# A change to a kernel

A Trainium2 kernel in raw Bass. Each change is traced through the code before it is run; then its result is given, and at the end why.

## The inputs

From the reference program:

~~~python
kernel_name = 'mk_conv_attn_hybrid_d2_conv_nhwc512_r4_845c35'
~~~

The reference program's inputs, by name, type and shape:

~~~text
x: float32 [16, 16, 48, 128]
L0_conv_Wq: float32 [128, 128]
L0_conv_Wk: float32 [128, 128]
L0_conv_Wv: float32 [128, 128]
L0_conv_Wo: float32 [128, 128]
L0_conv_rel_pos_bias: float32 [95, 8]
L0_conv_particle_rel_pos_bias: float32 [31, 8]
L1_attn_Wq: float32 [128, 128]
L1_attn_Wk: float32 [128, 128]
L1_attn_Wv: float32 [128, 128]
L1_attn_W1: float32 [16, 256]
L1_attn_b1: float32 [16]
L1_attn_w2: float32 [16]
L1_attn_b2: float32 [1]
L1_ffn_gate_w: float32 [8, 128]
L1_ffn_w1: float32 [8, 128, 512]
L1_ffn_b1: float32 [8, 512]
L1_ffn_w2: float32 [8, 512, 128]
L1_ffn_b2: float32 [8, 128]
~~~

## The kernel

This version passes the check below. Parts that the changes do not touch are left out, as marked.

~~~python
import concourse.bass as bass
from concourse import mybir
from contextlib import ExitStack
from math import ceil
F32 = mybir.dt.float32
BF16 = mybir.dt.bfloat16
I32 = mybir.dt.int32
ALU = mybir.AluOpType
ACT = mybir.ActivationFunctionType
AX = mybir.AxisListType
P = 128
H, HD = 8, 16
HID = 16
E, F = 8, 512
# ... lines 15 to 17 left out
TICKS = 24
HALF = 384
QUERIES = 256
SLOTS = 4
def score_steps(nb_blocks):
    steps = []
    for quad in range(2):
        for lo in range(0, P * nb_blocks, QUERIES):
            for kb in range((lo + QUERIES) // P):
                q0 = max(lo, kb * P)
                steps.append((quad, lo, kb, q0, lo + QUERIES - q0))
    return steps
# ... lines 30 to 36 stand in the diff
        if 0 <= d < len(STEPS):
            return stage, d
    return None, None
AT = {t: [] for t in range(TICKS)}
# ... lines 41 to 59 stand in the diff
for _s in range(6):
# ... lines 61 to 83 stand in the diff
    units = list(MAX_AT[t])
    uses = list(AT[t])
    step = max(1, len(units) // max(1, len(uses)))
    out = []
    while units or uses:
        out += units[:step]
# ... lines 90 to 100 left out
class Pass:
# ... lines 102 to 104 left out
    def has(self, stage):
        return stage in self.stages
    def batch(self, stage):
        return self.b + (3 - STAGES.index(stage))
    def side(self, stage):
        return (self.odd + 3 - STAGES.index(stage)) % 2
# ... lines 111 to 114 left out
def positive(count):
    return not isinstance(count, int) or count > 0
def hybrid_kernel(nc, x, Wq0, Wk0, Wv0, Wo0, rel_t, rel_n, Wq1, Wk1, Wv1, W1, b1, w2, b2,
                  gate_w, ew1, eb1, ew2, eb2, out, capacity=None):
    NB, N, T, C = x.shape
    TB = T // 8
    L = N * T
# ... lines 122 to 147 left out
    with ctx:
        def sb(name, shape, dt=F32):
            return ctx.enter_context(nc.sbuf_tensor(name, shape, dt))
# ... lines 151 to 153 left out
        rows_dram = nc.dram_tensor("expert_rows", [E * CAP, ROW], F32).ap()
        ident = sb("ident", [P, P])
        group_avg = sb("group_avg", [P, P])
        mask8 = sb("mask8", [P, 8])
# ... lines 158 to 165 stand in the diff
        token_ids = sb("token_ids", [P, TB], I32)
        ids_int = sb("ids_int", [P, 40], I32)
        wq0, wk0, wv0, wo0 = (sb(n_, [P, P]) for n_ in ("wq0", "wk0", "wv0", "wo0"))
# ... lines 169 to 177 left out
        xT = sb("xT", [P, L])
        gn_stats = sb("gn_stats", [P, 2, 6])
        gn_mv = sb("gn_mv", [P, 2])
        gn_small = sb("gn_small", [P, 8])
        xnT = sb("xnT", [P, L])
        qk_parts = sb("qk_parts_sb", [P, 2, 3, L], BF16)
        q_max = sb("q_max", [112, H, L], BF16)
# ... lines 185 to 192 stand in the diff
        k_parts = sb("k_parts", [99, H, L], BF16)
        v_aug = sb("v_aug", [P, 2, TB, H, 32])
        probs0 = sb("probs0", [P, 3, 4, QUERIES])
        headsT_raw = sb("headsT_raw", [P, 2, L])
        head_scale = sb("head_scale", [P, 2 * H])
        heads = sb("heads", [P, TB, P])
        headsT = sb("headsT", [P, L])
# ... lines 200 to 206 stand in the diff
        b_rep = sb("b_rep", [P, 2, L])
        v1 = sb("v1", [P, 2, TB, P])
        hidden = sb("hidden", [P, SLOTS, 4, L])
# ... lines 210 to 219 left out
        chosen = sb("chosen", [P, TB, E], BF16)
# ... lines 221 to 223 left out
        logits = ctx.enter_context(nc.psum_tensor("logits", [P, 2, 512], F32))
        av_bank = ctx.enter_context(nc.psum_tensor("av_bank", [P, 512], F32))
# ... lines 226 to 238 left out
        xn_ready = sem("xn_ready")
        parts_ready = sem("parts_ready")
        parts_stored = sem("parts_stored")
        max_loaded = [sem(f"max_loaded_{quad}") for quad in range(2)]
        max_done = sem("max_done")
        max_parts_ready = sem("max_parts_ready")
        score_loaded = [sem(f"score_loaded_{quad}") for quad in range(2)]
        max_rows_loaded = sem("max_rows_loaded")
# ... lines 247 to 265 left out
        ring_read = sem("ring_read")
# ... lines 267 to 313 left out
        def expert_loads(sp):
            sp.wait_ge(rows_sent, 16 + 192 * NB)
            sp.sem_inc(sp_passed, 1)
            def body(pair, e0):
                for r in range(2):
# ... lines 319 to 327 left out
                    sp.dma_start(down_b[r], eb2[ex, :].unsqueeze(0).to_broadcast([P, P])).then_inc(expert_in[r], 16)
# ... lines 329 to 337 left out
            for r in range(2):
                sp.wait_ge(chunk_added[r], 48 * E * CHUNKS // 2)
        def expert_products(pe):
            mm = nc.tensor.matmul
            def body(pair, e0):
                def transpose_rows(n):
# ... lines 344 to 350 left out
                    last.then_inc(rowsT_filled, 1)
# ... lines 352 to 361 left out
                def down(n):
# ... lines 363 to 370 left out
                    last.then_inc(down_filled, 1)
# ... lines 372 to 394 left out
        def expert_vector(dve):
            v = nc.vector
            def body(pair, e0):
# ... lines 398 to 403 left out
                def weigh(n):
# ... lines 405 to 426 left out
                    v.memset(gn_small[:, 6:7], 0.0).then_inc(chunk_ready, 1)
# ... lines 428 to 456 left out
        def _(sp):
            def load_x(c):
                for tb in range(TB):
                    sp.dma_start(x_in[:, tb, :], x[c, :, 8 * tb:8 * tb + 8, :]).then_inc(x_loaded, 16)
# ... lines 461 to 484 left out
            for j in range(3):
                sp.dma_start(k_parts[96 + j:97 + j, :, :], q_parts[96:97, :, :]).then_inc(copies_in, 16)
            sp.wait_ge(copies_in, 16 * 21)
            sp.sem_inc(x2_stored, 16)
            def store_block(ps, stage, s):
                b = ps.batch(stage)
                sp.wait_ge(ring_read, ps.number((stage, "attended", s)) + 1)
# ... lines 492 to 507 left out
            def load_scores(c, quad):
                if positive(count := (c - 1) * 48 + 24 * (quad + 1)):
                    sp.wait_ge(scores_filled, count)
                    sp.sem_inc(sp_passed, 1)
                load_parts(c, quad, q_parts, 0, (0, 0, 1, 1, 0, 2), score_loaded[quad])
                load_parts(c, quad, k_parts, 1, (0, 1, 0, 1, 2, 0), score_loaded[quad])
# ... lines 514 to 520 stand in the diff
                for t in range(TICKS):
                    if ps.has("max"):
                        c = ps.batch("max")
# ... lines 524 to 532 stand in the diff
                        if t == 0 and positive(count := c * 2):
# ... lines 534 to 540 stand in the diff
                              .then_inc(parts_stored, 16)
                            sp.wait_ge(parts_stored, c * 16 + 16)
                            sp.sem_inc(sp_passed, 1)
                            load_max(c, 0)
                    if ps.has("end") and t == 4:
                        store_block(ps, "end", 5)
# ... lines 547 to 557 left out
        @block.gpsimd
        def _(pool):
            g = nc.gpsimd
# ... lines 561 to 567 stand in the diff
            def select(tile_, op, fill, base, pattern, cm):
                g.affine_select(out=tile_, in_=tile_, compare_op=op, fill=fill, base=base, pattern=pattern,
                                channel_multiplier=cm)
                pool.drain()
            select(ident[:], ALU.not_equal, 1.0, 0, [[-1, P]], 1)
# ... lines 573 to 580 left out
            select(mask8[:], ALU.is_ge, 0.0, 15, [[16, 8]], -1)
            for q in range(3):
                v = onehot_k[32 * q:32 * q + 32, :].rearrange("p (n t) -> p n t", t=8)
                select(v, ALU.not_equal, 1.0, 0, [[0, 16], [1, 8]], -1)
            pool.drain()
            for q in range(3):
# ... lines 587 to 594 stand in the diff
                   [[0, TB], [1, 16], [0, 8]], 1)
            g.memset(v_aug[:, :, :, :, 16:17], 1.0)
            g.iota(ids_int[:, 0:16], pattern=[[-8, 16]], base=0, channel_multiplier=1)
            g.iota(ids_int[:, 16:16 + TB], pattern=[[8, TB]], base=0, channel_multiplier=1)
            g.iota(ids_int[:, 24:32], pattern=[[1, E]], base=0, channel_multiplier=0)
            g.iota(ids_int[:, 32:40], pattern=[[-1, E]], base=E, channel_multiplier=0)
# ... lines 601 to 604 left out
            pool.dma_start(rows_dram.rearrange("(a p) c -> p a c", p=P),
                           clear_row.unsqueeze(1).to_broadcast([P, E * CAP // P, ROW])).then_inc(rows_sent, 16)
# ... lines 607 to 615 left out
            def sums(ps, q):
                b, side = ps.batch("add"), ps.side("add")
# ... lines 618 to 623 left out
                for o in range(3):
                    last = g.tensor_scalar(hidden[:, q % SLOTS, o, :], b_rep[:, side], 1.0,
                                           a_cols[:, side, a_col(q, o):a_col(q, o) + 1], ALU.mult, ALU.add)
                last.then_inc(sums_ready, 1)
            def body(ps):
                for t in range(TICKS):
                    if ps.has("add"):
# ... lines 631 to 638 stand in the diff
                            pool.wait_ge(ring_read, ps.number(("pre", ("q", "k")[w], 1)) + 1)
                            pool.sem_inc(pool_passed, 1)
                            g.tensor_copy(qk_parts[:, w, 1, :], qk_rest[w])
                            pool.drain()
                            g.tensor_tensor(qk_parts[:, w, 2, :], qk_rest[w], qk_parts[:, w, 1, :],
                                            ALU.subtract).then_inc(parts_ready, 1)
                    if ps.has("end") and t >= 16:
# ... lines 646 to 651 left out
                        for m in range(3 * (t - 16) // 2, 3 * (t - 15) // 2):
                            tb, k = divmod(m, 2)
# ... lines 654 to 659 left out
        def _(act):
# ... lines 661 to 671 left out
            def exp_scores(c, d, pair):
                n_ = STEPS[d][4]
# ... lines 674 to 684 left out
            def body(ps):
                for t in range(TICKS):
# ... lines 687 to 690 left out
                    if ps.has("add"):
                        b, side = ps.batch("add"), ps.side("add")
                        act.wait_ge(sums_ready, b * 24 + (t + 1))
                        s.activation(hidden[:, t % SLOTS, 0:3, :], hidden[:, t % SLOTS, 0:3, :], ACT.Tanh)
                    if ps.has("end") and t == 1:
                        exp_logits(ps.batch("end"), 5)
                    if ps.has("add") and t >= 5 and t % 4 == 1:
                        exp_logits(ps.batch("add"), t // 4 - 1)
                    if ps.has("add"):
# ... lines 700 to 706 stand in the diff
            expert_gelu(act)
        @block.tensor
        def _(pe):
            mm = nc.tensor.matmul
# ... lines 711 to 722 left out
            def fill_scores(c, d, pair):
                quad, lo, kb, q0, n_ = STEPS[d]
                if d == 0 and pair == 0 and not positive(c):
                    pe.wait_ge(copies_in, 16 * 21)
# ... lines 727 to 733 stand in the diff
                bank = scores[:, pair].rearrange("p (j l) -> p j l", j=2)
# ... lines 735 to 741 stand in the diff
                quad, lo, kb, q0, n_ = STEPS[d]
                pe.wait_ge(scores_read, c * 48 + (2 * d + 2))
                group = sum(g < d for g in LAST_OF_GROUP)
                if kb == 0:
                    if positive(count := c * 6 + group):
                        pe.wait_ge(av_copied, count)
                for g in range(4):
                    last = mm(av_bank[32 * g:32 * g + 32, q0 - lo:q0 - lo + n_], v_aug[:, side, kb, 4 * quad + g, :],
                              probs0[:, d % 3, g, 0:n_], start=(kb == 0), stop=(d in LAST_OF_GROUP),
                              skip_group_check=True)
                last.then_inc(av_done, 1)
            def add_logits(b, q):
                k = q % 4
                pe.wait_ge(tanh_done, b * 24 + (q + 1))
                if k == 0:
                    if positive(count := b * 6 + q // 4):
                        pe.wait_ge(probs1_ready, count)
                for half in range(2):
                    for g in range(4):
                        last = mm(logits[32 * g:32 * g + 32, half, 0:HALF], w2_shifted[:, k, :],
                                  hidden[:, q % SLOTS, g, HALF * half:HALF * half + HALF], start=(k == 0), stop=(k == 3))
                last.then_inc(logits_added, 1)
            def fill(ps, use):
# ... lines 765 to 767 left out
                def after(name_, i_):
                    pe.wait_ge(ring_read, ps.number((stage, name_, i_)) + 1)
# ... lines 770 to 776 left out
                elif name in ("q", "k", "v"):
                    pe.wait_ge(xn_ready, c + 1)
# ... lines 779 to 805 left out
                if positive(count := ps.number(use) - (RING - 1)):
                    pe.wait_ge(ring_read, count)
                cols = slice(HALF * i, HALF * i + HALF) if isinstance(i, int) else None
                last = None
                if name in ("xT", "headsT", "x1T", "normT"):
                    src = {"xT": x_in, "headsT": heads, "x1T": x1n, "normT": rows}[name]
                    for j in range(3):
                        last = nc.tensor.transpose(bank[:, P * j:P * j + P], src[:, 3 * i + j, 0:P], ident[:])
                elif name == "group_mean":
                    last = mm(bank[:, 0:1], group_avg[:], gn_mv[:, 0:1], start=True, stop=True)
                elif name == "group_var":
                    last = mm(bank[:, 0:1], group_avg[:], gn_small[:, 2:3], start=True, stop=True)
                elif name in ("q", "k"):
                    last = mm(bank[:, 0:HALF], (wq0 if name == "q" else wk0)[:], xnT[:, cols], start=True, stop=True)
                elif name in ("v", "V"):
                    src, w = (xnT, wv0) if name == "v" else (x1nT, wv1T)
                    for j in range(3):
                        tb = 3 * i + j
                        last = mm(bank[:, P * j:P * j + P], src[:, P * tb:P * tb + P], w[:], start=True, stop=True)
                elif name == "max":
                    h, n_, qb, lo, keys, part = MAX_UNITS[i]
                    for j in range(n_):
                        last = mm(bank[:, keys * j:keys * j + keys], q_max[:, h + j, P * qb:P * qb + P],
                                  k_max[:, h + j, lo:lo + keys], start=True, stop=True)
                elif name == "maxT":
                    last = nc.tensor.transpose(bank[0:4 * TB, 0:P], neg_max[:, i].rearrange("p h q -> p (h q)"), ident[:])
                elif name == "heads":
                    for j in range(2):
                        for quad in range(2):
                            last = nc.tensor.transpose(bank[:, P * (2 * j + quad):P * (2 * j + quad) + P],
                                                       headsT_raw[:, quad, P * (2 * i + j):P * (2 * i + j) + P], ident[:])
                elif name == "project":
                    for j in range(3):
                        tb = 3 * i + j
                        last = mm(bank[:, P * j:P * j + P], headsT[:, P * tb:P * tb + P], wo0[:], start=True, stop=True)
                elif name in ("A", "B"):
                    last = mm(bank[:, 0:HALF], (map_a if name == "A" else map_b)[:], x1nT[:, cols],
                              start=True, stop=True)
                elif name == "probsT":
                    for j in range(3):
                        kb = 3 * i[1] + j
                        last = nc.tensor.transpose(bank[:, P * j:P * j + P], probs1[:, P * kb:P * kb + P], ident[:])
                elif name == "attended":
                    for kb in range(TB):
                        last = mm(bank[:, 0:P], probs1T[:, P * kb:P * kb + P], v1[:, ps.side(stage), kb, :],
                                  start=(kb == 0), stop=(kb == TB - 1))
                elif name == "gate":
                    for tb in range(TB):
# ... lines 854 to 866 stand in the diff
                last.then_inc(ring_filled, 1)
# ... lines 868 to 901 stand in the diff
        def _(dve):
            v = nc.vector
            def rsqrt_seed(y, var):
                v.tensor_scalar(y.bitcast(I32), var.bitcast(I32), -0.5, float(0x5F3759DF), ALU.mult, ALU.add)
            def rsqrt_step(y, var, tmp):
                v.scalar_tensor_tensor(tmp, y, -0.5, y, ALU.mult, ALU.mult)
                dve.drain()
                v.tensor_tensor(tmp, tmp, var, ALU.mult)
# ... lines 910 to 915 stand in the diff
            dve.drain()
            v.tensor_tensor(xT[0:96, 0:64 * H], xnT[0:96, 0:64 * H], tn_hi.rearrange("p w h -> p (w h)"), ALU.subtract)
            dve.drain()
            v.tensor_copy(tn_mid, xT[0:96, 0:64 * H].rearrange("p (w h) -> p w h", h=H))
            dve.drain()
            v.tensor_tensor(tn_lo, xT[0:96, 0:64 * H].rearrange("p (w h) -> p w h", h=H), tn_mid, ALU.subtract)
# ... lines 922 to 932 left out
            v.memset(gn_small[:, 0:1], 0.0).then_inc(setup_dve, 1)
# ... lines 934 to 945 left out
            v.memset(gn_small[:, 0:1], 0.0).then_inc(setup_dve, 1)
# ... lines 947 to 950 left out
            v.memset(gn_small[:, 0:1], 0.0).then_inc(setup_dve, 1)
            def norm_stats(which, src, tb):
                v.bn_stats(ln_stats[:, which, tb, :], src)
# ... lines 954 to 963 stand in the diff
                    rsqrt_step(y, var, tmp)
            def normed(which, src, dst, tb):
                return v.tensor_scalar(dst[:, tb, 0:P], src[:, tb, :], ln_mv[:, which, tb, 0:1],
                                       ln_small[:, which, 1, tb:tb + 1], ALU.subtract, ALU.mult)
            def read(ps, use):
                stage, name, i = use
# ... lines 970 to 974 left out
                dve.wait_ge(ring_filled, ps.number(use) + 1)
                if name == "xT":
                    v.tensor_copy(xT[:, cols], bank[:, 0:HALF])
                    v.bn_stats(gn_stats[:, i, :], bank[:, 0:HALF]).then_inc(ring_read, 1)
# ... lines 979 to 981 left out
                elif name == "group_mean":
                    v.tensor_copy(gn_small[:, 0:1], bank[:, 0:1]).then_inc(ring_read, 1)
                    dve.drain()
                    v.tensor_tensor(gn_small[:, 1:2], gn_mv[:, 0:1], gn_small[:, 0:1], ALU.subtract)
                    dve.drain()
# ... lines 987 to 993 stand in the diff
                        if positive(count := c * 16):
                            dve.wait_ge(parts_stored, count)
                        if positive(count := c * 2):
                            dve.wait_ge(parts_ready, count)
                    v.tensor_scalar(qk_parts[:, w, 0, cols], bank[:, 0:HALF], scale, None, ALU.mult)
                    dve.drain()
                    last = v.scalar_tensor_tensor(qk_rest[w][:, cols], bank[:, 0:HALF], scale, qk_parts[:, w, 0, cols],
                                                  ALU.mult, ALU.subtract)
                    last.then_inc(ring_read, 1)
                elif name == "v":
                    if positive(count := (c - 1) * 24):
                        dve.wait_ge(av_done, count)
                    v.tensor_copy(v_aug[:, ps.side(stage), 3 * i:3 * i + 3, :, 0:HD],
                                  bank[:, 0:HALF].rearrange("p (b h d) -> p b h d", b=3, d=HD)).then_inc(ring_read, 1)
                elif name == "max":
                    h, n_, qb, lo, keys, part = MAX_UNITS[i]
                    v.tensor_reduce(max_halves[:, h:h + n_, part], bank[:, 0:n_ * keys].rearrange("p (h k) -> p h k", h=n_),
                                    AX.X, ALU.max, negate=True).then_inc(ring_read, 1)
                    if i % QUAD_UNITS == QUAD_UNITS - 1:
                        quad = i // QUAD_UNITS
                        halves = max_halves[:, 4 * quad:4 * quad + 4]
                        dve.drain()
                        v.tensor_copy(neg_max[:, quad, :, 0:4], halves[:, :, 0:4])
                        v.tensor_reduce(neg_max[:, quad, :, 4:6], halves[:, :, 4:8].rearrange("p h (q a) -> p h q a", a=2),
                                        AX.X, ALU.min)
# ... lines 1019 to 1036 stand in the diff
                    dve.drain()
                    v.tensor_tensor(heads[:, 2 * i:2 * i + 2, :].rearrange("p b (h d) -> p (b h) d", d=HD),
                                    by_head[:, :, 0:HD], head_scale[:].unsqueeze(2).to_broadcast([P, 2 * H, HD]),
                                    ALU.mult).then_inc(ring_read, 1)
                elif name in ("headsT", "x1T", "normT"):
                    dst = {"headsT": headsT, "x1T": x1nT, "normT": x2nT}[name]
                    v.tensor_copy(dst[:, cols], bank[:, 0:HALF]).then_inc(ring_read, 1)
                elif name == "project":
# ... lines 1045 to 1047 left out
                    v.tensor_tensor(x1_, bank[:, 0:HALF].rearrange("p (b c) -> p b c", b=3), x1_, ALU.add) \
                     .then_inc(ring_read, 1)
                elif name == "A":
                    v.tensor_tensor(a_masked.rearrange("p (o i) -> p o i", i=8),
                                    bank[:, 0:HALF].rearrange("p (o i) -> p o i", i=8),
                                    mask8[:].unsqueeze(1).to_broadcast([P, HALF // 8, 8]), ALU.mult) \
                     .then_inc(ring_read, 1)
                    dve.drain()
                    last = v.tensor_reduce(a_cols[:, ps.side(stage), 48 * i:48 * i + 48],
                                           a_masked.rearrange("p (o i) -> p o i", i=8), AX.X, ALU.add)
                    if i == 1:
                        last.then_inc(ab_ready, 1)
                elif name == "B":
# ... lines 1061 to 1063 left out
                    v.tensor_scalar(b_rep[:, ps.side(stage), cols], bank[:, 0:HALF], b1_col[:], None, ALU.add) \
                     .then_inc(ring_read, 1)
                elif name == "V":
                    v.tensor_copy(v1[:, ps.side(stage), 3 * i:3 * i + 3, :],
                                  bank[:, 0:HALF].rearrange("p (b c) -> p b c", b=3)).then_inc(ring_read, 1)
                elif name == "probsT":
                    s_, half = i
                    v.tensor_copy(probs1T[:, HALF * half:HALF * half + HALF], bank[:, 0:HALF]).then_inc(ring_read, 1)
                elif name == "attended":
# ... lines 1073 to 1076 left out
                    v.scalar_tensor_tensor(x2[:, i, :], bank[:, 0:P], row_scale[:, i % 2:i % 2 + 1],
                                           x1[:, ps.side(stage), i, :], ALU.mult, ALU.add).then_inc(ring_read, 1)
                    dve.drain()
                    norm_stats(1, x2[:, i, :], i)
                elif name == "gate":
# ... lines 1082 to 1084 left out
                    v.tensor_tensor(rt[:, 0], g_, rs[:, 0, 0, :].unsqueeze(2).to_broadcast([P, TB, E]),
                                    ALU.subtract).then_inc(ring_read, 1)
                elif name == "position":
                    n_ = TB * E
                    v.tensor_tensor(rt[:, 7], bank[:, 0:n_].rearrange("p (b e) -> p b e", e=E), over_b(counts[:]), ALU.add)
                    dve.drain()
                    v.tensor_tensor(counts[:], counts[:], bank[:, n_:n_ + E], ALU.add).then_inc(ring_read, 1)
# ... lines 1092 to 1110 left out
            def take_best(k):
# ... lines 1112 to 1119 left out
                else:
                    v.tensor_tensor(chosen[:], first, second, ALU.add).then_inc(chosen_ready, 1)
# ... lines 1122 to 1133 left out
            def write_tags():
                dve.drain()
                v.tensor_scalar(rs[:, 8], rs[:, 6], float(CAP), float(NOWHERE), ALU.is_ge, ALU.mult)
                v.scalar_tensor_tensor(rs[:, 9], rs[:, 7], float(CAP), rs[:, 6], ALU.mult, ALU.add)
                v.tensor_tensor(rows[:, :, 129], rs[:, 3, 0, :], rs[:, 5, 1, :], ALU.mult)
# ... lines 1139 to 1144 stand in the diff
            v.tensor_scalar(rt[:, 0:2, :, :].rearrange("p a b e -> p (a b e)")[:, 0:16], ids_int[:, 0:16], 0.0, None,
                            ALU.is_ge)
            v.tensor_scalar(rs[:, 0, 0, :], ids_int[:, 16:16 + TB], -40.0, None, ALU.add)
# ... lines 1148 to 1155 left out
            def body(ps):
                for t in range(TICKS):
                    parts = tick_order(t)
                    stage, d = score_step(t, VALUES_AT + 1)
                    if ps.has(stage) and d in LAST_OF_GROUP:
                        c = ps.batch(stage)
                        quad, lo = STEPS[d][:2]
                        dve.wait_ge(av_done, c * 24 + (d + 1))
                        v.tensor_copy(headsT_raw[:, quad, lo:lo + QUERIES], av_bank[:, 0:QUERIES]) \
# ... lines 1165 to 1171 stand in the diff
                                read(ps, use)
                        if t % 4 == 0 and slot == 1 and ps.has(stage) and blk >= 0:
                            c = ps.batch(stage)
                            if blk == 0 and not positive(c):
                                dve.wait_ge(rows_sent, 16)
                            dve.wait_ge(logits_added, c * 24 + 4 * (blk + 1))
                            if positive(count := c * 6 + blk):
                                dve.wait_ge(probs1_ready, count)
                            v.tensor_reduce(logit_bias[:, 0:1], logits[:, :, 0:HALF], AX.XY, ALU.max, negate=True)
# ... lines 1181 to 1241 stand in the diff
            passes(dve, body)
            expert_vector(dve)
_INS = ['x', 'L0_conv_Wq', 'L0_conv_Wk', 'L0_conv_Wv', 'L0_conv_Wo', 'L0_conv_rel_pos_bias',
# ... lines 1245 to 1261 left out
~~~

## The check

Each version is built for the chip and then run in the instruction-level simulator with its race detector on. The run must end, and the outputs must be finite and agree with the reference within bounds. A version can fail by a data race, a semaphore race, a deadlock, NaN or inf, wrong values, a read of memory that it has not written, or a refusal by the build. The simulator fills memory that was never written with NaN and refuses most reads of bytes that still belong to an earlier tile.

## Change 1, to the kernel above

~~~diff
--- before.py
+++ after.py
@@ -30,7 +30,7 @@
 STEPS = score_steps(6)
 LAST_OF_GROUP = [d for d, s in enumerate(STEPS) if d + 1 == len(STEPS) or STEPS[d + 1][:2] != s[:2]]
 STAGES = ("pre", "max", "mid", "add", "end")
-FILL_AT, EXP_AT, VALUES_AT = 36, 37, 38
+FILL_AT, EXP_AT, VALUES_AT = 34, 35, 36
 def score_step(t, first):
     for stage in ("max", "mid"):
         d = TICKS * STAGES.index(stage) + t - first
@@ -41,19 +41,19 @@
 AT[1] += [("pre", "xT", 0)]
 AT[2] += [("pre", "xT", 1)]
 AT[3] += [("pre", "group_mean", 0)]
-AT[6] += [("pre", "group_var", 0)]
-AT[8] += [("pre", "q", 0), ("pre", "q", 1)]
+AT[4] += [("pre", "group_var", 0)]
+AT[9] += [("pre", "q", 0), ("pre", "q", 1)]
 AT[13] += [("pre", "k", 0), ("pre", "k", 1)]
-AT[14] += [("pre", "v", 0), ("pre", "v", 1)]
-AT[9] += [("max", "maxT", 0)]
-AT[22] += [("max", "maxT", 1)]
-AT[5] += [("mid", "heads", 0)]
-AT[9] += [("mid", "heads", 1)]
-AT[15] += [("mid", "heads", 2)]
-AT[10] += [("mid", "headsT", 0)]
-AT[11] += [("mid", "project", 0)]
-AT[16] += [("mid", "headsT", 1)]
-AT[17] += [("mid", "project", 1)]
+AT[15] += [("pre", "v", 0), ("pre", "v", 1)]
+AT[8] += [("max", "maxT", 0)]
+AT[20] += [("max", "maxT", 1)]
+AT[3] += [("mid", "heads", 0)]
+AT[7] += [("mid", "heads", 1)]
+AT[13] += [("mid", "heads", 2)]
+AT[9] += [("mid", "headsT", 0)]
+AT[10] += [("mid", "project", 0)]
+AT[14] += [("mid", "headsT", 1)]
+AT[15] += [("mid", "project", 1)]
 AT[20] += [("mid", "x1T", 0), ("mid", "x1T", 1)]
 AT[21] += [("mid", "B", 0), ("mid", "B", 1), ("mid", "A", 0), ("mid", "A", 1)]
 AT[22] += [("mid", "V", 0), ("mid", "V", 1)]
@@ -61,23 +61,25 @@
     _stage, _at = ("add", 4 * _s) if _s < 5 else ("end", -4)
     AT[_at + 6] += [(_stage, "probsT", (_s, 0)), (_stage, "probsT", (_s, 1))]
     AT[_at + 7] += [(_stage, "attended", _s)]
-AT[6] += [("end", "normT", 0), ("end", "normT", 1)]
-AT[7] += [("end", "gate", 0)]
-AT[11] += [("end", "position", 0)]
+AT[7] += [("end", "normT", 0), ("end", "normT", 1)]
+AT[8] += [("end", "gate", 0)]
+AT[12] += [("end", "position", 0)]
 MAX_PARTS = [(0, 0, P, 2), (1, 0, 2 * P, 2), (2, 0, 3 * P, 1), (3, 0, 4 * P, 1), (4, 0, 320, 1), (4, 320, 320, 1),
              (5, 0, HALF, 1), (5, HALF, HALF, 1)]
 MAX_UNITS = [(h, n, qb, lo, keys, part) for quad in range(2) for part, (qb, lo, keys, n) in enumerate(MAX_PARTS)
              for h in range(4 * quad, 4 * quad + 4, n)]
 QUAD_UNITS = len(MAX_UNITS) // 2
-MAX_COUNTS = [(("pre", 22), 1), (("pre", 23), 4), (("max", 0), 5), (("max", 1), 5), (("max", 2), 3), (("max", 3), 4),
-              (("max", 5), 3), (("max", 6), 3),
-              (("max", 9), 1), (("max", 10), 2), (("max", 11), 1), (("max", 13), 2), (("max", 14), 4), (("max", 15), 4), (("max", 16), 3),
-              (("max", 17), 5), (("max", 18), 1), (("max", 19), 2), (("max", 20), 2), (("max", 21), 1)]
+MAX_COUNTS = [(("pre", 22), 3), (("pre", 23), 5), (("max", 0), 4), (("max", 1), 4), (("max", 2), 3), (("max", 3), 3),
+              (("max", 4), 2), (("max", 5), 3), (("max", 6), 1),
+              (("max", 7), 1), (("max", 8), 3), (("max", 9), 3), (("max", 10), 1), (("max", 11), 3), (("max", 12), 3),
+              (("max", 13), 1), (("max", 14), 2), (("max", 15), 2), (("max", 16), 1), (("max", 17), 4), (("max", 18), 2),
+              (("max", 19), 2)]
 assert sum(n for _, n in MAX_COUNTS) == len(MAX_UNITS)
 MAX_AT = {t: [] for t in range(TICKS)}
 for (_stage, _t), _n in MAX_COUNTS:
     _first = sum(len(units) for units in MAX_AT.values())
     MAX_AT[_t] += [(_stage, "max", _u) for _u in range(_first, _first + _n)]
+NORM_AT = ((4, 3), (5, 0), (5, 2), (6, 0))
 RING = 3
 PARTS = 4
 def tick_order(t):
@@ -158,8 +160,8 @@
         onehot_k = sb("onehot_k", [96, P], BF16)
         bias_q = sb("bias_q", [96, H, L], BF16)
         before_lt = sb("before_lt", [P, P], BF16)
-        before_le = sb("before_le", [P, P], BF16)
-        before_mid = sb("before_mid", [P, P], BF16)
+        before_same = sb("before_same", [P, P], BF16)
+        same = sb("same", [P, P], BF16)
         ones_bf = sb("ones_bf", [P, P], BF16)
         expert_ids = sb("expert_ids", [P, E])
         tie_rank = sb("tie_rank", [P, E])
@@ -185,8 +187,7 @@
         k_max = sb("k_max", [112, H, L], BF16)
         neg_max = sb("neg_max", [P, 2, 4, TB])
         max_halves = sb("max_halves", [P, H, len(MAX_PARTS)])
-        max_rest = sb("max_rest", [4 * TB, P])
-        max_parts = sb("max_parts", [4 * TB, 2, 3, P], BF16)
+        max_parts = sb("max_parts", [4 * TB, 2, 2, P], BF16)
         qk_rest = [xT[:], x_in[:].rearrange("p b c -> p (b c)")]
         a_masked = xnT[:, 0:HALF]
         q_parts = sb("q_parts", [99, H, L], BF16)
@@ -200,7 +201,7 @@
         x1 = sb("x1", [P, 2, TB, P])
         ln_stats = sb("ln_stats", [P, 2, TB, 6])
         ln_mv = sb("ln_mv", [P, 2, TB, 2])
-        ln_small = sb("ln_small", [P, 2, 3, TB])
+        ln_small = sb("ln_small", [P, 2, 3, TB + 1])
         x1n = heads
         x1nT = headsT
         a_cols = sb("a_cols", [P, 2, L // 8])
@@ -514,7 +515,7 @@
             def load_max_rows(c, quad):
                 sp.wait_ge(max_parts_ready, c * 2 + (quad + 1))
                 sp.sem_inc(sp_passed, 1)
-                for j in range(3):
+                for j in range(2):
                     sp.dma_start(q_parts[96 + j:97 + j, 4 * quad:4 * quad + 4, :], max_parts[:, quad, j, :]) \
                       .then_inc(max_rows_loaded, 16)
             def body(ps):
@@ -524,9 +525,9 @@
                         if t == 2:
                             load_max(c, 1)
                             load_scores(c, 0)
-                        if t == 14:
+                        if t == 13:
                             load_scores(c, 1)
-                        if t in (11, 23):
+                        if t in (8, 20):
                             load_max_rows(c, t // 12)
                     if ps.has("pre"):
                         c = ps.batch("pre")
@@ -534,7 +535,7 @@
                             sp.wait_ge(parts_ready, count)
                             sp.sem_inc(sp_passed, 1)
                             load_x(c)
-                        if t == 17:
+                        if t == 18:
                             sp.wait_ge(parts_ready, c * 2 + 2)
                             sp.sem_inc(sp_passed, 1)
                             sp.dma_start(parts_dram[c].rearrange("w p j l -> p w j l"), qk_parts[:, :, :, :]) \
@@ -561,7 +562,7 @@
             for tile_ in (ident[:], group_avg[:], mask8[:], onehot_k[:], hot_t, hot_n, v_aug[:]):
                 g.memset(tile_, 0.0)
                 pool.drain()
-            for tile_, v in ((before_lt[:], 1.0), (before_le[:], 1.0), (before_mid[:], 1.0), (ones_bf[:], 1.0),
+            for tile_, v in ((before_lt[:], 1.0), (before_same[:], 1.0), (same[:], 1.0), (ones_bf[:], 1.0),
                              (q_parts[96:99, :, :], 1.0), (neg_max[:], 0.0), (w2_shifted[:], 0.0), (counts[:], 0.0), (clear_row, 0.0)):
                 g.memset(tile_, v)
                 pool.drain()
@@ -587,8 +588,11 @@
                 v = onehot_k[32 * q:32 * q + 32, :].rearrange("p (n t) -> p n t", t=8)
                 select(v, ALU.not_equal, 1.0, 8, [[1, 16], [0, 8]], -1)
             select(before_lt[:].rearrange("p (n t) -> p n t", t=8), ALU.is_ge, 0.0, -1, [[8, 16], [0, 8]], -1)
-            select(before_le[:].rearrange("p (n t) -> p n t", t=8), ALU.is_ge, 0.0, 7, [[8, 16], [0, 8]], -1)
-            select(before_mid[:], ALU.is_ge, 0.0, -1, [[1, P]], -1)
+            for tile_ in (same, before_same):
+                v = tile_[:].rearrange("p (n t) -> p n t", t=8)
+                select(v, ALU.is_ge, 0.0, 7, [[8, 16], [0, 8]], -1)
+                select(v, ALU.is_ge, 0.0, 0, [[-8, 16], [0, 8]], 1)
+            select(before_same[:], ALU.is_ge, 0.0, -1, [[1, P]], -1)
             select(hot_t.rearrange("p (b n t) -> p b n t", n=16, t=8), ALU.not_equal, 1.0, -47,
                    [[8, TB], [0, 16], [1, 8]], 1)
             select(hot_n.rearrange("p (b n t) -> p b n t", n=16, t=8), ALU.not_equal, 1.0, -15,
@@ -631,8 +635,8 @@
                         sums(ps, t)
                     if ps.has("pre"):
                         c = ps.batch("pre")
-                        w = t - 15
-                        if t in (15, 16):
+                        w = t - 16
+                        if t in (16, 17):
                             if positive(count := c * 16):
                                 pool.wait_ge(parts_stored, count)
                                 pool.sem_inc(pool_passed, 1)
@@ -700,7 +704,7 @@
                         col = a_col(t, 3)
                         s.activation(hidden[:, t % SLOTS, 3, :], b_rep[:, side], ACT.Tanh,
                                      bias=a_cols[:, side, col:col + 1]).then_inc(tanh_done, 1)
-                    if ps.has("end") and t == 8:
+                    if ps.has("end") and t == 9:
                         act.wait_ge(ring_read, ps.number(("end", "gate", 0)) + 1)
                         s.activation(rt[:, 1, :, :], rt[:, 0, :, :], ACT.Exp).then_inc(gate_exp, 1)
             passes(act, body)
@@ -727,7 +731,7 @@
                     pe.wait_ge(setup_pool, 1)
                 if STEPS[d][1:3] == (0, 0) and pair == 0:
                     pe.wait_ge(score_loaded[quad], c * 192 + 192)
-                    pe.wait_ge(max_rows_loaded, c * 96 + 48 * (quad + 1))
+                    pe.wait_ge(max_rows_loaded, c * 64 + 32 * (quad + 1))
                 if positive(count := c * 48 + (2 * d + pair - 1)):
                     pe.wait_ge(scores_read, count)
                 h = 4 * quad + 2 * pair
@@ -735,7 +739,7 @@
                 mm(bank[:, :, 0:n_], onehot_k[:], bias_q[:, h:h + 2, q0 - P * kb:q0 - P * kb + n_],
                    start=True, stop=False, skip_group_check=True)
                 for j in range(2):
-                    last = mm(bank[:, j, 0:n_], k_parts[0:99, h + j, P * kb:P * kb + P], q_parts[0:99, h + j, q0:q0 + n_],
+                    last = mm(bank[:, j, 0:n_], k_parts[0:98, h + j, P * kb:P * kb + P], q_parts[0:98, h + j, q0:q0 + n_],
                               start=False, stop=True, skip_group_check=True)
                 last.then_inc(scores_filled, 1)
             def weigh_values(c, side, d):
@@ -854,13 +858,16 @@
                         last = mm(bank[:, E * tb:E * tb + E], x2nT[:, P * tb:P * tb + P], gateT[:], start=True, stop=True)
                 elif name == "position":
                     n_ = TB * E
-                    mm(bank[:, 0:n_], before_mid[:], chosen[:].rearrange("p b e -> p (b e)"), start=True, stop=False,
+                    mm(bank[:, 0:n_], before_same[:], chosen[:].rearrange("p b e -> p (b e)"), start=True, stop=False,
                        skip_group_check=True)
-                    for tb in range(TB):
-                        for other in range(TB):
-                            if other != tb:
-                                mm(bank[:, E * tb:E * tb + E], (before_le if other < tb else before_lt)[:],
-                                   chosen[:, other, :], start=False, stop=False, skip_group_check=True)
+                    for other in range(TB):
+                        mm(bank[:, 0:n_], before_lt[:], chosen[:, other, :].unsqueeze(1).to_broadcast([P, TB, E]),
+                           start=False, stop=False, skip_group_check=True)
+                    for other in range(TB - 1):
+                        later = TB - 1 - other
+                        mm(bank[:, n_ - E * later:n_], same[:],
+                           chosen[:, other, :].unsqueeze(1).to_broadcast([P, later, E]),
+                           start=False, stop=False, skip_group_check=True)
                     for tb in range(TB):
                         last = mm(bank[:, n_:n_ + E], ones_bf[:], chosen[:, tb, :], start=False, stop=(tb == TB - 1),
                                   skip_group_check=True)
@@ -868,34 +875,21 @@
             def body(ps):
                 for t in range(TICKS):
                     parts = tick_order(t)
-                    if ps.has("end") and t == 0:
-                        add_logits(ps.batch("end"), TICKS - 1)
-                    if ps.has("add") and t % 4 == 2:
-                        add_logits(ps.batch("add"), t - 2)
-                    if ps.has("add") and t > 0 and t % 4 in (3, 0):
-                        add_logits(ps.batch("add"), t - 1)
-                    for use in parts[0]:
-                        if ps.has(use[0]):
-                            fill(ps, use)
-                    stage, d = score_step(t, FILL_AT)
-                    if ps.has(stage):
-                        fill_scores(ps.batch(stage), d, 0)
-                    for use in parts[1]:
-                        if ps.has(use[0]):
-                            fill(ps, use)
-                    if ps.has("add") and t % 4 == 2:
-                        add_logits(ps.batch("add"), t - 1)
-                    if ps.has(stage):
-                        fill_scores(ps.batch(stage), d, 1)
-                    for use in parts[2]:
-                        if ps.has(use[0]):
-                            fill(ps, use)
-                    stage, d = score_step(t, VALUES_AT)
-                    if ps.has(stage):
-                        weigh_values(ps.batch(stage), ps.side(stage), d)
-                    for use in parts[3]:
-                        if ps.has(use[0]):
-                            fill(ps, use)
+                    fill_stage, step = score_step(t, FILL_AT)
+                    values_stage, weighed = score_step(t, VALUES_AT)
+                    stage, q = ("add", t - 1) if t else ("end", TICKS - 1)
+                    for slot in range(PARTS):
+                        if slot == 0 and q % 4 and ps.has(stage):
+                            add_logits(ps.batch(stage), q)
+                        for use in parts[slot]:
+                            if ps.has(use[0]):
+                                fill(ps, use)
+                        if slot < 2 and ps.has(fill_stage):
+                            fill_scores(ps.batch(fill_stage), step, slot)
+                        if slot == 2 and q % 4 == 0 and ps.has(stage):
+                            add_logits(ps.batch(stage), q)
+                        if slot == 2 and ps.has(values_stage):
+                            weigh_values(ps.batch(values_stage), ps.side(values_stage), weighed)
             passes(pe, body)
             expert_products(pe)
         @block.vector
@@ -910,6 +904,7 @@
                 dve.drain()
                 v.scalar_tensor_tensor(y, tmp, 1.5, y, ALU.add, ALU.mult)
             v.memset(xnT[0:96, 0:64 * H], 0.0).then_inc(setup_dve, 1)
+            v.memset(ln_mv[:], 1.0)
             dve.wait_ge(tables_in, 16 * 8)
             dve.wait_ge(made, 1)
             v.tensor_copy(tn_hi, xnT[0:96, 0:64 * H].rearrange("p (w h) -> p w h", h=H))
@@ -954,10 +949,11 @@
                 dve.drain()
                 v.bn_aggr(ln_mv[:, which, tb, :], ln_stats[:, which, tb, :])
             def norm_scale(which, k):
-                var, y, tmp = (ln_small[:, which, r, :] for r in range(3))
+                n_ = TB + which
+                var, y, tmp = (ln_small[:, which, r, 0:n_] for r in range(3))
                 dve.drain()
                 if k == 0:
-                    v.tensor_scalar(var, ln_mv[:, which, :, 1], 1e-5, None, ALU.add)
+                    v.tensor_scalar(var[:, 0:TB], ln_mv[:, which, :, 1], 1e-5, None, ALU.add)
                     dve.drain()
                     rsqrt_seed(y, var)
                 else:
@@ -987,7 +983,7 @@
                     v.scalar_tensor_tensor(gn_small[:, 2:3], gn_small[:, 1:2], gn_small[:, 1:2], gn_mv[:, 1:2],
                                            ALU.mult, ALU.add).then_inc(var_ready, 1)
                 elif name == "group_var":
-                    v.tensor_scalar(gn_small[:, 3:4], bank[:, 0:1], 1e-5, None, ALU.add).then_inc(ring_read, 1)
+                    v.tensor_scalar(ln_small[:, 1, 0, TB:TB + 1], bank[:, 0:1], 1e-5, None, ALU.add).then_inc(ring_read, 1)
                 elif name in ("q", "k"):
                     w, scale = (0, HD ** -0.5) if name == "q" else (1, 1.0)
                     if i == 0:
@@ -1019,18 +1015,15 @@
                         dve.drain()
                         v.memset(gn_small[:, 6:7], 0.0).then_inc(max_done, 1)
                 elif name == "maxT":
-                    if positive(count := (c - 1) * 96 + 48 * (i + 1)):
+                    if positive(count := (c - 1) * 64 + 32 * (i + 1)):
                         dve.wait_ge(max_rows_loaded, count)
                     n_ = 4 * TB
                     v.tensor_copy(max_parts[:, i, 0, :], bank[0:n_, 0:P])
                     dve.drain()
-                    v.tensor_tensor(max_rest[:], bank[0:n_, 0:P], max_parts[:, i, 0, :], ALU.subtract) \
+                    v.tensor_tensor(max_parts[:, i, 1, :], bank[0:n_, 0:P], max_parts[:, i, 0, :], ALU.subtract) \
                      .then_inc(ring_read, 1)
                     dve.drain()
-                    v.tensor_copy(max_parts[:, i, 1, :], max_rest[:])
-                    dve.drain()
-                    v.tensor_tensor(max_parts[:, i, 2, :], max_rest[:], max_parts[:, i, 1, :], ALU.subtract) \
-                     .then_inc(max_parts_ready, 1)
+                    v.memset(gn_small[:, 7:8], 0.0).then_inc(max_parts_ready, 1)
                 elif name == "heads":
                     by_head = bank[:, 0:4 * P].rearrange("p (h d) -> p h d", d=32)
                     v.reciprocal(head_scale[:], by_head[:, :, HD])
@@ -1139,6 +1132,7 @@
                 v.tensor_tensor(rows[:, :, 131], rs[:, 3, 1, :], rs[:, 5, 1, :], ALU.mult)
                 v.tensor_copy(rows[:, :, 130], rs[:, 7, 0, :])
                 v.tensor_copy(rows[:, :, 128].bitcast(I32), token_ids[:])
+            def write_slots():
                 dve.drain()
                 v.tensor_tensor(slots[:], rs[:, 8], rs[:, 9], ALU.add).then_inc(slots_ready, 1)
                 v.tensor_scalar(token_ids[:], token_ids[:], float(L), None, ALU.add)
@@ -1165,7 +1159,7 @@
                          .then_inc(av_copied, 1)
                     stage, blk = ("add", t // 4 - 1) if t else ("end", 5)
                     x1_ = x1[:, ps.side("mid")]
-                    half = slice(0, 3) if t == 13 else slice(3, 6)
+                    half = slice(0, 3) if t < 15 else slice(3, 6)
                     for slot in range(PARTS):
                         for use in parts[slot]:
                             if ps.has(use[0]):
@@ -1181,61 +1175,58 @@
                             dve.drain()
                             v.tensor_scalar(logit_bias[:, 1:2], logit_bias[:, 0:1], b2_col[:], b2_col[:], ALU.subtract,
                                             ALU.add).then_inc(max1_ready, 1)
-                        if ps.has("pre") and t == 7:
+                        if ps.has("pre") or ps.has("end"):
+                            if (t, slot) in NORM_AT:
+                                norm_scale(1, NORM_AT.index((t, slot)))
+                        if ps.has("pre") and t == 7 and slot == 1:
                             dve.drain()
-                            if slot == 0:
-                                rsqrt_seed(gn_small[:, 4:5], gn_small[:, 3:4])
-                                dve.drain()
-                            if slot < 3:
-                                rsqrt_step(gn_small[:, 4:5], gn_small[:, 3:4], gn_small[:, 5:6])
-                            else:
-                                v.tensor_scalar(xnT[:], xT[:], gn_small[:, 0:1], gn_small[:, 4:5], ALU.subtract, ALU.mult) \
-                                 .then_inc(xn_ready, 1)
+                            v.tensor_scalar(xnT[:], xT[:], gn_small[:, 0:1], ln_small[:, 1, 1, TB:TB + 1], ALU.subtract,
+                                            ALU.mult).then_inc(xn_ready, 1)
                         if ps.has("end"):
                             c = ps.batch("end")
-                            if t == 4:
-                                norm_scale(1, slot)
-                            if t == 5 and slot < 2:
-                                if slot == 0:
+                            if t == 6 and slot in (1, 3):
+                                if slot == 1:
                                     dve.drain()
                                     dve.wait_ge(rows_sent, 16 + c * 192)
-                                for tb in range(3 * slot, 3 * slot + 3):
+                                for tb in range(3 * (slot // 2), 3 * (slot // 2) + 3):
                                     last = normed(1, x2, rows, tb)
-                                if slot == 1:
+                                if slot == 3:
                                     last.then_inc(x2n_ready, 1)
-                            if t == 9 and slot == 0:
+                            if t == 10 and slot == 0:
                                 gate_probs(c)
-                            if t == 9 and slot == 1:
+                            if t == 10 and slot == 1:
                                 mark_best(0)
-                            if t == 9 and slot == 2:
+                            if t == 10 and slot == 2:
                                 take_best(0)
-                            if t == 10 and slot == 0:
+                            if t == 10 and slot == 3:
                                 mark_best(1)
-                            if t == 10 and slot == 1:
+                            if t == 11 and slot == 0:
                                 take_best(1)
-                            if t == 12 and slot == 0:
+                            if t == 12 and slot == 3:
                                 place()
-                            if t == 12 and slot == 1:
+                            if t == 13 and slot == 0:
                                 place_sums()
-                            if t == 12 and slot == 2:
+                            if t == 13 and slot == 2:
                                 write_tags()
+                            if t == 14 and slot == 0:
+                                write_slots()
                         if ps.has("mid"):
-                            if t in (13, 18) and slot == 0:
+                            if t in (11, 16) and slot == 3:
                                 dve.drain()
                                 for tb in range(half.start, half.stop):
                                     v.bn_stats(ln_stats[:, 0, tb, :], x1_[:, tb, :])
-                            if t in (13, 18) and slot == 1:
+                            if t == 12 and slot == 3 or t == 17 and slot == 1:
                                 dve.drain()
                                 for tb in range(half.start, half.stop):
                                     v.bn_aggr(ln_mv[:, 0, tb, :], ln_stats[:, 0, tb, :])
-                            if t == 18 and slot >= 2:
+                            if t == 17 and slot >= 2:
                                 norm_scale(0, slot - 2)
-                            if t == 19 and slot < 2:
-                                norm_scale(0, slot + 2)
-                            if t == 19 and slot >= 2:
-                                if slot == 2:
+                            if t == 18 and slot in (1, 3):
+                                norm_scale(0, 2 + slot // 2)
+                            if t == 19 and slot in (1, 3):
+                                if slot == 1:
                                     dve.drain()
-                                for tb in range(3 * (slot - 2), 3 * (slot - 2) + 3):
+                                for tb in range(3 * (slot // 2), 3 * (slot // 2) + 3):
                                     last = normed(0, x1_, x1n, tb)
                                 if slot == 3:
                                     last.then_inc(x1n_ready, 1)
~~~

### Trace

1. The hunks, in order.
 - FILL/EXP/VALUES_AT drop by 2.
 - The AT ticks of group_var, q, v, maxT, heads, headsT, project, normT, gate and position move.
 - MAX_COUNTS is rewritten and NORM_AT is added.
 - `before_le`/`before_mid` become `before_same`/`same`.
 - `max_rest` goes and `max_parts` has 2 parts. `ln_small` gains a column.
 - The SP row loads (2 instead of 3), load_scores, store and Pool split move in time.
 - ACT's gate exp moves to t=9. The waits on max_rows_loaded become 64/32.
 - The score contraction is 98 rows. The position matmuls are rewritten.
 - The PE body becomes a slot loop.
 - DVE gets a `ln_mv` memset, a merged rsqrt, a new maxT, `write_slots`, and new ticks for the norms and routing.

2. Score timetable. STEPS has 2+4+6=12 per quad, 24 in all. With 34, the fill of d runs at max tick d+10: d=0 at 10, d=12 at 22, d=23 at mid tick 9. Exp is one tick later and values two. DVE copies groups d=1,5,11,13,17,23 at 14, 18, 0, 2, 6, 12. `heads` i needs columns 256i of both quads, so groups d=13, 17, 23. Heads sit at 3, 7, 13, each one tick after its copy. The av_copied wait inside fill lies in omitted lines. DVE overwrites quad 0 columns 0:256 of `headsT_raw` at tick 14. Their reader, heads 0, was awaited by DVE through ring_filled at tick 3. This holds.

3. MAX_COUNTS. Pre 3+5=8; then 4,4,3,3,2,3,1 gives 28 at tick 6; then 1,3,3,1,3,3,1,2,2,1,4,2,2 gives 56 at tick 19. QUAD_UNITS = 2+2+6*4 = 28, total 56, so the assert holds. maxT 0 at 8 follows quad 0, and maxT 1 at 20 follows quad 1. load_max(c,1) at t=2 precedes unit 28 at 7. load_max(c,0) at pre 18 precedes tick 22.

4. max_rows_loaded. Two DMAs give 32 per quad and 64 per batch. PE waits `c * 64 + 32 * (quad + 1)`: for c=0, 32 then 64; for c=1, 96 then 128. Can quad 1's increments fill quad 0's wait? Quad 1's loads need max_parts_ready 2c+2, hence maxT 1 on PE at tick 20, behind PE's own wait at tick 10. No. DVE's reuse wait `(c - 1) * 64 + 32 * (i + 1)` for c=1, i=0 is 32, which is quad 0's loads of batch 0. It matches.

5. Overwriting q_parts. load_scores(c,1) at t=13 waits scores_filled (c-1)*48+48, whose last fill is at mid tick 9. SP is not held by anything later. Its row load at 20 comes behind that wait. Quad 0's old fills ended at tick 21 of the previous pass, and load_scores(c,0) at t=2 waits for them.

6. maxT parts. DVE writes part 0, drains, then writes bank minus part 0 straight to bf16. That has one PSUM input, which is legal. It drains, then a memset of `gn_small[:, 7:8]` carries the increment; the tile has 8 columns. Is the lost third part a value error? The row adds the same shift to every key of a query, so softmax cancels it. Row 98 is dropped on both operands (`0:98`), so its 1.0 fill does no harm.

7. PE's add_logits. q = t-1: t=1 gives q=0, t=4 gives 3, t=5 gives 4, t=0 gives 23 for "end". DVE at t=4 slot 1 wants logits_added 4, and PE issues q=3 in slot 0 of t=4 after ACT's tick 3. Can q=4 at t=5 slot 2 deadlock? It waits probs1_ready b*6+1, from ACT's exp_logits at t=5, fed by DVE t=4 slot 1. ACT's exp at t=5 uses scores filled at t=4. No cycle. q=0 at t=1 waits b*6, produced by ACT's end exp at t=1, fed by DVE t=0 and PE q=23 at slot 0 of t=0. Also acyclic. That wait also covers the DVE and ACT reads of the logits banks before start=True.

8. Merged rsqrt. Who writes `ln_small[:, 1, 0, TB]`? group_var's read at tick 4, before (4,3), since reads precede the norm call in each slot. Who writes `ln_mv[:, 1, :, 1]` before any attended? The new memset to 1.0, so no NaN. k=0 seeds and k=1..3 make three steps; the old group path also made three. A pass with "end" but no "pre" reuses an old finite column. End's attended 5 is at tick 3, before; the next batch's attended 0 at tick 7 comes after `normed` at t=6. Drains stand before t=6 slot 1 and t=7 slot 1. xnT is ready at 7 and q is at 9.

9. LayerNorm 0. Project 0 at 10, stats at 11, aggregate at 12. Project 1 at 15, stats at 16, aggregate at 17 slot 1. k=0,1 at 17 slots 2,3; `2 + slot // 2` gives 2 and 3 at 18. normed at 19 covers tb 0..2 and 3..5, and x1T is at 20. `half` is 0:3 for t 11,12 and 3:6 for 16,17. headsT 1 at 14 has read `heads` before the alias x1n is written.

10. Routing. normed at 6, normT 7, gate 8, ACT 9, gate_probs 10, chosen_ready 11, position 12, place at 12 slot 3, tags 13, slots 14, Pool from 16. rs[:, 8] and rs[:, 9] have no printed writer between tags and slots, and write_slots drains first. token_ids is copied before it is advanced.

11. Position masks. before_lt: p < 8n. same: 8n ≤ p ≤ 8n+7. before_same: same and p < j. For other=tb, before_same+before_lt equals the old before_mid. For other<tb, before_lt+same equals before_le. For other>tb, only before_lt. Columns for other=0: later=5, 8:48; for other=4: later=1, 40:48. The first matmul clears the bank bits, and counts at 48:56 then overwrite and accumulate. The moving operand is [P,6,8] with step 0 against a flat output of 48. Element counts match; the Trainium skill does not say that a repeated moving read is barred. All other users of the old names are unseen.

12. Pre path. q at 9, k at 13, Pool splits at 16 and 17 behind ring_read, SP stores at 18 on parts_ready 2c+2. v at 15 waits av_done (c-1)*24, met at mid tick 11. SBUF shrinks by about 1 KiB.

13. Weighing up: no fault is found. The riskiest new access is the seven-column rsqrt reading `ln_mv` before any attended, closed by `v.memset(ln_mv[:], 1.0)`. Some doubt remains over the mixed-rank broadcast operand and the omitted waits. The forecast is a pass.

Verdict before the run: it passes the check (chance of passing: 83 in 100).

### Result

The version passed the check. It also gave the right result on a Trainium2 chip.

## Why change 1 passed

A near version read memory that it had not written, or went out of bounds:

~~~text
RuntimeError: Attempt to read data for sbuf tensor ln_mv (id: 53) accessed memory that's uninitialized
~~~

From that version to this one:

~~~diff
--- before.py
+++ after.py
@@ -80,4 +80,5 @@
     _first = sum(len(units) for units in MAX_AT.values())
     MAX_AT[_t] += [(_stage, "max", _u) for _u in range(_first, _first + _n)]
+NORM_AT = ((4, 3), (5, 0), (5, 2), (6, 0))
 RING = 3
 PARTS = 4
@@ -904,4 +905,5 @@
                 v.scalar_tensor_tensor(y, tmp, 1.5, y, ALU.add, ALU.mult)
             v.memset(xnT[0:96, 0:64 * H], 0.0).then_inc(setup_dve, 1)
+            v.memset(ln_mv[:], 1.0)
             dve.wait_ge(tables_in, 16 * 8)
             dve.wait_ge(made, 1)
@@ -1175,7 +1177,8 @@
                                             ALU.add).then_inc(max1_ready, 1)
                         if ps.has("pre") or ps.has("end"):
-                            if t in (4, 5) and slot in (1, 3):
-                                norm_scale(1, 2 * (t - 4) + slot // 2)
+                            if (t, slot) in NORM_AT:
+                                norm_scale(1, NORM_AT.index((t, slot)))
                         if ps.has("pre") and t == 7 and slot == 1:
+                            dve.drain()
                             v.tensor_scalar(xnT[:], xT[:], gn_small[:, 0:1], ln_small[:, 1, 1, TB:TB + 1], ALU.subtract,
                                             ALU.mult).then_inc(xn_ready, 1)
~~~

The riskiest point is the merged reciprocal square root. `norm_scale(1, ...)` used to run only under `ps.has("end")`, after all six `attended` reads had filled `ln_mv[:, 1]` through `norm_stats`. It now also runs under `ps.has("pre") or ps.has("end")`, so that the group variance in column TB of `ln_small` shares the work.

A batch meets "pre" before its "add" and "end" stages. At the first "pre" tick 4 slot 3, `v.tensor_scalar(var[:, 0:TB], ln_mv[:, which, :, 1], 1e-5, None, ALU.add)` therefore reads six variances that no `attended` has produced. `v.memset(ln_mv[:], 1.0)` supplies them. The drains in the setup code and at the head of `norm_scale` stand between that write and the read.

The near version made the same kind of early call, at (4, 1), without the memset. Its message names `ln_mv` as uninitialized, which fits this read. The deciding rule, that unwritten memory may as a rule not be read, comes from the check's terms and the message.

The six filler results are not consumed: `normed(1, ...)` stays under "end", by which time k=0 has run again on real statistics. Column TB is written by the `group_var` read at tick 4 before the (4, 3) call. The `xnT` instruction at t=7 has its own drain.

The trace in hindsight. Step 8 decided it: it found the early call, named the columns unwritten at that time and closed them with the memset. The near run confirms that this was the real risk.

Recounted and right:
- the 56 max units, with 28 at tick 6
- the 64/32 semaphore counts
- the copy ticks 14, 18, 0, 2, 6, 12
- three rsqrt steps
- the mask sums and the column ranges 8:48 and 40:48

The result settles step 11's doubt over the broadcast moving operand, in the simulator and on the chip. Steps 2, 7 and 10 leaned partly on left-out lines: the av_copied wait in `fill`, ACT's `exp_logits`, and the routing helpers.

To carry over. When a computation is merged with another and so starts running in an earlier pipeline stage, check for the first pass that every column it reads already has a writer, including columns whose results go unused.
